# A change to a kernel

A Trainium2 kernel in raw Bass. Each change is traced through the code before it is run; then its result is given, and at the end why.

## The inputs

From the reference program:

~~~python
kernel_name = 'mk_gnn_ffn_d4_gnn_r32_202eb6'
~~~

The reference program's inputs, by name, type and shape:

~~~text
x: float32 [3125, 256]
src: int32 [50000]
dst: int32 [50000]
L0_gnn_W: float32 [256, 256]
L0_gnn_att_src: float32 [4, 64]
L0_gnn_att_dst: float32 [4, 64]
L0_gnn_bias: float32 [256]
L0_ffn_router_w: float32 [8, 256]
L0_ffn_w1: float32 [8, 256, 256]
L0_ffn_b1: float32 [8, 256]
L0_ffn_w2: float32 [8, 256, 256]
L0_ffn_b2: float32 [8, 256]
L1_gnn_W1: float32 [256, 256]
L1_gnn_a1_src: float32 [4, 64]
L1_gnn_a1_dst: float32 [4, 64]
L1_gnn_W2: float32 [256, 256]
L1_gnn_a2_src: float32 [1, 256]
L1_gnn_a2_dst: float32 [1, 256]
L1_ffn_U_i: float32 [256, 256]
L1_ffn_V_i: float32 [256, 256]
L1_ffn_b_i: float32 [256]
L1_ffn_U_f: float32 [256, 256]
L1_ffn_V_f: float32 [256, 256]
L1_ffn_b_f: float32 [256]
L1_ffn_U_c: float32 [256, 256]
L1_ffn_V_c: float32 [256, 256]
L1_ffn_b_c: float32 [256]
L1_ffn_U_o: float32 [256, 256]
L1_ffn_V_o: float32 [256, 256]
L1_ffn_b_o: float32 [256]
L2_gnn_W1: float32 [256, 256]
L2_gnn_b1: float32 [256]
L2_gnn_W2: float32 [256, 256]
L2_gnn_b2: float32 [256]
L2_gnn_W3: float32 [256, 256]
L2_gnn_b3: float32 [256]
L2_ffn_Wr: float32 [256, 8]
L2_ffn_br: float32 [8]
L2_ffn_ln_g: float32 [8, 256]
L2_ffn_ln_b: float32 [8, 256]
L2_ffn_W1: float32 [8, 256, 1024]
L2_ffn_b1: float32 [8, 1024]
L2_ffn_W2: float32 [8, 1024, 256]
L2_ffn_b2: float32 [8, 256]
L3_gnn_W: float32 [256, 256]
L3_ffn_Wg: float32 [256, 8]
L3_ffn_bg: float32 [8]
L3_ffn_W1: float32 [8, 256, 512]
L3_ffn_b1: float32 [8, 512]
L3_ffn_W2: float32 [8, 512, 256]
L3_ffn_b2: float32 [8, 256]
~~~

## The kernel

This version passes the check below. Parts that the changes do not touch are left out, as marked.

~~~python
import concourse.bass as bass
from concourse import mybir
from contextlib import ExitStack, contextmanager
N, E, D = 3125, 50000, 256
P, T = 125, 25
HUGE = 1.0e30
CAP = 3.0e38
TOL = 2.0 ** -18
EPS = 1e-5
W, FOLD, ROWE = 17, 782, 3070
SLOTS = 56
ROWS, LINE, LIST = 4 * W, 32 * 5, 96 * 5
GROUPS = [range(4 * g, min(4 * g + 4, T)) for g in range(7)]
# ... lines 14 to 18 left out
class Sig:
    def __init__(self, sem):
        self.sem, self.count, self.base = sem, 0, 0
    def by(self, k=1, times=1):
        self.count += k * times
        return self.sem, k
    def at(self, n):
        return self.sem, self.base + n
    def now(self):
        return self.sem, self.count
class Bodies:
    def __init__(self, block):
        self.block, self.given = block, set()
# ... lines 32 to 34 left out
    def tensor(self, fn):
        return self.body("tensor", self.block.tensor, fn)
    def vector(self, fn):
        return self.body("vector", self.block.vector, fn)
# ... lines 39 to 42 left out
    def sync(self, fn):
        return self.body("sync", self.block.sync, fn)
# ... lines 45 to 49 left out
class Core:
    def __init__(self, nc, a):
        self.nc, self.a = nc, a
        self.signals, self.spare, self.tensors, self.way = {}, {}, 0, "main"
    def sig(self, name, kind=""):
        key = self.way + kind, name
        if key not in self.signals:
            spare = self.spare.setdefault(self.way + kind, [])
            self.signals[key] = spare.pop() if spare else Sig(self.nc.alloc_semaphore(f"{self.way}{kind}_{name}"))
        s = self.signals[key]
        s.base = s.count
        return s
# ... lines 62 to 75 left out
    def sigs(self, name, n):
        return [self.sig(f"{name}{i}") for i in range(n)]
    def sb(self, ctx, shape, dt=f32):
        self.tensors += 1
        return ctx.enter_context(self.nc.sbuf_tensor(f"sb{self.tensors}", shape, dt))
    def bank(self, i, n=512, rows=128):
        return self.PS[0:rows, i, 0:n]
def broadcast_row(ap, parts):
    return ap.unsqueeze(0).broadcast_to([parts, ap.shape[0]])
def two_starts(e, out, src, sig):
    for lo, hi in ((0, 112), (112, P)):
        e.dma_start(out[lo:hi], src[lo:hi]).then_inc(*sig.by(16))
# ... lines 88 to 92 left out
    def __init__(self, k, ctx, src, dst, tag="ln", loaded=None):
        self.loaded = loaded
        self.src, self.dst, self.k = src, dst, k
        self.st, self.mv, self.rs = k.sb(ctx, [P, T, 6]), k.sb(ctx, [P, T, 2]), k.sb(ctx, [P, T, 2])
        self.both, self.apart = k.sb(ctx, [P, T, 2]), k.sb(ctx, [P, T])
        self.stats, self.root, self.normed = k.sig(tag + "_stats"), k.sig(tag + "_root"), k.sig(tag + "_normed")
# ... lines 99 to 105 left out
    def vector(self, e, rows=True, counted=False):
# ... lines 107 to 151 left out
    def __init__(self, k, src, XT, normed=None, banks=8):
        self.k, self.src, self.XT, self.normed, self.banks = k, src, XT, normed, banks
        self.full = k.sig("xt_full")
        self.out = [k.sig("xt_low"), k.sig("xt_high")]
# ... lines 156 to 180 left out
    def vector(self, e, beside=None):
        for g in range(7):
            e.wait_ge(*self.full.at(2 * g + 2))
            out, src = self.piece(g, 1)
            e.tensor_copy(out, src).then_inc(*self.out[1].by())
            if beside is not None:
                beside(e, GROUPS[g])
    def wait(self, e, g):
        e.wait_ge(*self.out[0].at(g + 1))
        e.wait_ge(*self.out[1].at(g + 1))
class RowsGemm:
    def __init__(self, k, turned, w, loaded):
        self.k, self.turned, self.w, self.loaded = k, turned, w, loaded
        self.full = k.sig("rows_full")
        self.out = [k.sig("rows_even"), k.sig("rows_odd")]
    def bank(self, i):
        return (6 + i) % 8
# ... lines 198 to 202 left out
        for i, ts in enumerate(PAIRS):
# ... lines 204 to 227 left out
class EdgeTable:
    def __init__(self, k, c):
        self.k, self.flat = k, k.EP.rearrange("r c -> (r c)")
# ... lines 231 to 248 left out
        self.floats, self.lasts, self.rows_set, self.counted, self.tallied, self.summed, self.placed, self.vs = (
            k.sig(s) for s in ("dst_floats", "lasts_spread", "rows_set", "begins_counted", "edges_tallied",
                               "edges_summed", "begins_placed", "vstep"))
        self.found_in = k.softs("found_in", 5)
    def sync(self, e):
        dst = self.k.a["dst"]
        e.dma_start(self.de[:, :], dst.rearrange("(p c) -> p c", p=P)).then_inc(*self.dst_in.by(16))
        e.dma_start(self.se[:, :], self.k.a["src"].rearrange("(p c) -> p c", p=P)).then_inc(*self.src_in.by(16))
# ... lines 257 to 287 left out
        rows = self.k.a["dst"].rearrange("(p c) -> p c", p=P)
# ... lines 289 to 307 left out
        vs, rec, sf, over = self.vs, self.rec, self.sf, self.over
# ... lines 309 to 345 left out
        vs, over = self.vs, self.over
# ... lines 347 to 363 left out
        k, vs, af, tot = self.k, self.vs, self.af, self.tot
# ... lines 365 to 393 left out
class Adjacency:
    FIRST, LAST = range(0, 8), range(8, W)
    def __init__(self, k, ctx, odd, id16):
# ... lines 397 to 405 left out
        self.sums_out, self.cut, self.out = k.sig("sums_out"), k.sig("field_cut"), k.sig("field_out")
# ... lines 407 to 451 left out
    def scalar_fields(self, e, t):
# ... lines 453 to 465 left out
        e.activation(self.mask[:, :], self.A[:, 0:N], ACT.Relu, bias=self.huge[:, 0:1],
                     scale=-HUGE).then_inc(*self.neg_made.by())
    def scalar_cols(self, e, t):
# ... lines 469 to 471 left out
        for g in range(7):
            js = GROUPS[g]
            e.wait_ge(*self.cols_full.at(7 * m + g + 1))
            e.activation(self.cols[:, js[0]:js[-1] + 1, :].rearrange("p t i -> p (t i)"),
                         k.bank(self.col_bank(g), len(js) * P, P), ACT.Copy).then_inc(*self.cols_out.by())
# ... lines 477 to 506 left out
    def sync(self, e, t):
        m = self.order(t)
        e.wait_ge(*self.neg_made.at(m + 1))
        two_starts(e, self.k.NEG[t], self.mask[:, :], self.neg_out)
        e.wait_ge(*self.cols_out.at(7 * (m + 1)))
        two_starts(e, self.k.ADJ16[t], self.cols[:, :, :].rearrange("p t i -> p (t i)"), self.adj_out)
# ... lines 513 to 515 left out
class InverseRoots:
    def __init__(self, k, ctx):
        self.k, self.tmp = k, k.sb(ctx, [P, T, 3])
        self.vs, self.summed, self.rooted = k.sig("root_step"), k.sig("deg_ready"), k.sig("deg_rooted")
# ... lines 520 to 528 left out
        k, tmp, vs = self.k, self.tmp, self.vs
# ... lines 530 to 534 left out
class Heads:
    def __init__(self, k, ctx, turned, WT, WN, AB, H, C, HA, SD):
        self.k, self.turned, self.H, self.C, self.HA, self.SD = k, turned, H, C, HA, SD
        self.inputs = (WT, WN, AB)
        self.n, self.terms = D + 2 * H, H * (C + 1)
        self.w, self.wn = k.sb(ctx, [128, 2, self.n]), k.sb(ctx, [128, 2, D])
        self.ab = k.sb(ctx, [128, 2, 2 * H])
        self.w_in, self.wn_in, self.ab_in = k.sig("w_in"), k.sig("wn_in"), k.sig("ab_in")
        self.wa_full, self.wa_out, self.ones_set = k.sig("wa_full"), k.sig("wa_out"), k.sig("ones_set")
        self.full, self.out, self.terms_out = k.sig("rows_full"), k.sig("rows_out"), k.sig("terms_out")
    def sync(self, e):
        for t, ap, s in zip((self.wn[:, :, :], self.ab[:, :, :], self.w[:, :, 0:D]),
                            (self.inputs[1], self.inputs[2], self.inputs[0]),
                            (self.wn_in, self.ab_in, self.w_in)):
            e.dma_start(t, ap.rearrange("(k p) n -> p k n", p=128)).then_inc(*s.by(16))
    def ones(self):
        return self.HA[:, :, 0:self.terms].rearrange("p t (h c) -> p t h c", c=self.C + 1)
    def gpsimd(self, e):
        e.memset(self.ones()[:, :, :, self.C:self.C + 1], 1.0).then_inc(*self.ones_set.by())
    def tensor_first(self, e):
        e.wait_ge(*self.wn_in.at(16))
        e.wait_ge(*self.ab_in.at(16))
        for x in range(2):
            for c in range(2):
                m = e.matmul(self.k.PS[:, 7, 64 * x:64 * x + 2 * self.H], self.wn[:, c, x * 128:x * 128 + 128],
# ... lines 560 to 562 left out
    def scalar_first(self, e):
        e.wait_ge(*self.wa_full.at(1))
        src = self.k.PS[:, 7, 0:128].rearrange("p (x n) -> p x n", x=2)[:, :, 0:2 * self.H]
# ... lines 566 to 577 stand in the diff
            for n, t in enumerate(ts):
                for h in range(2):
                    m = e.matmul(k.PS[0:P, self.banks(i) + n, 0:self.n], self.turned.XT[:, h, t * P:t * P + P],
                                 self.w[:, h, :], start=h == 0, stop=h == 1)
            m.then_inc(*self.full.by())
    def scalar(self, e):
        k = self.k
        e.wait_ge(*self.ones_set.at(1))
        for i, ts in enumerate(PAIRS):
            n, b = len(ts), self.banks(i)
            e.wait_ge(*self.full.at(i + 1))
            for x, t in enumerate(ts):
                e.activation(self.ones()[:, t, :, 0:self.C],
                             k.PS[0:P, b + x, 0:D].rearrange("p (h c) -> p h c", c=self.C), ACT.Copy)
            e.activation(self.HA[:, ts[0]:ts[0] + n, self.terms:self.terms + 2 * self.H],
                         k.PS[0:P, b:b + n, D:self.n], ACT.Copy).then_inc(*self.out.by())
    def vector(self, e):
        e.wait_ge(*self.out.at(13))
        e.tensor_copy(self.SD[:, :, :], self.HA[:, :, self.terms:self.terms + 2 * self.H]).then_inc(
            *self.terms_out.by())
class ToTable:
    def __init__(self, k, heads):
        self.k, self.heads, self.out = k, heads, k.sig("table_out")
    def sync(self, e):
        h = self.heads
        rows = self.k.HR.rearrange("(t p) c -> p t c", p=P)
        for i0, i1 in ((0, 4), (4, 7), (7, 10), (10, 12), (12, 13)):
            t0, t1 = 2 * i0, min(2 * i1, T)
            e.wait_ge(*h.out.at(i1))
            two_starts(e, rows[:, t0:t1, :], h.HA[:, t0:t1, 0:h.terms + h.H], self.out)
    def sync_end(self, e):
        e.wait_ge(*self.out.now())
def by_edges(k, HA, SD, loops, close, odd):
    nc = k.nc
    with ExitStack() as ctx:
# ... lines 613 to 621 left out
        rows, picks = ([k.sb(ctx, [ROWS, n]) for _ in range(2)] for n in (LIST, P))
        hot_rows = k.sb(ctx, [ROWS, 4 * P])
        off, mx, M = k.sb(ctx, [P, 96]), k.sb(ctx, [P, 4, 96]), k.sb(ctx, [P, 4])
        dm = k.sb(ctx, [P, 9])
        dms = [k.sb(ctx, [P, 3, 9], bf16) for _ in range(2)]
        terms, part9 = k.sb(ctx, [128, W, 9]), k.sb(ctx, [P, 9])
# ... lines 628 to 640 left out
        vs = k.sig("vstep")
# ... lines 642 to 1061 left out
class CloseFirst:
    def __init__(self, k, ctx, bias):
        self.k, self.bias = k, bias
        self.rec, self.o, self.o2 = (k.sb(ctx, [P, 4, n]) for n in (1, 64, 64))
    def signals(self, k):
        self.vs, self.o_made, self.low_made, self.low_exp = (
            k.sig(s) for s in ("vstep", "o_made", "low_made", "low_exp"))
    def vector_first(self, e, b, acc):
        vs, rec, o = self.vs, self.rec, self.o
# ... lines 1071 to 1079 left out
    def scalar(self, e, b):
        e.wait_ge(*self.o_made.at(b + 1))
        e.activation(self.o2[:, :, :], self.o[:, :, :], ACT.Relu, scale=-1.0).then_inc(*self.low_made.by())
        e.wait_ge(*self.low_made.now())
        e.activation(self.o2[:, :, :], self.o2[:, :, :], ACT.Exp, scale=-1.0).then_inc(*self.low_exp.by())
# ... lines 1085 to 1091 left out
class CloseSecond:
    def __init__(self, k, ctx, H1):
        self.H1, self.rec = H1, k.sb(ctx, [P, 4, 1])
    def signals(self, k):
        self.vs = k.sig("vstep")
    def vector_first(self, e, b, acc):
        vs, rec = self.vs, self.rec
        x = self.H1[:, b, :].rearrange("p (h c) -> p h c", c=64)
# ... lines 1100 to 1104 left out
        e.wait_ge(*vs.now())
        e.tensor_scalar(x, x, 0.0, None, ALU.max).then_inc(*vs.by())
    def scalar(self, e, b):
# ... lines 1108 to 1146 stand in the diff
            return SETS[x][0] * P, len(SETS[x]) * P
        with k.block() as block:
            @block.sync
# ... lines 1150 to 1190 stand in the diff
                    if x < 3 and j == 17:
                        spread_half(2 * x + 3)
                    e.wait_ge(*masked.at(u + 1))
                    for n in range(len(SETS[x])):
                        if j == 0 and x > 0:
                            e.wait_ge(*sums_read.at(SETS[x - 1][0] + n + 1))
                        m = e.matmul(k.PS[0:P, n, 0:257], work[u % 7][:, n * P:n * P + P], HA[:, j, 0:257],
                                     start=j == 0, stop=j == T - 1)
                    m.then_inc(*multiplied.by())
            @block.scalar
            def _(e):
                def read_half(q):
                    x, ts = halves[q]
# ... lines 1204 to 1214 stand in the diff
                        lo, n = span(x)
                        if x < 3 and j == T - 1:
                            read_half(2 * x + 2)
# ... lines 1218 to 1224 left out
                        e.activation(work[u % 7][:, 0:n], R1[:, lo:lo + n], ACT.Relu,
                                     bias=s8[:, j:j + 1]).then_inc(*relued.by())
                    if u >= 3:
                        x, j = units[u - 3]
                        lo, n = span(x)
                        w = work[(u - 3) % 7]
                        e.wait_ge(*added.at(u - 2))
# ... lines 1232 to 1251 stand in the diff
                    e.wait_ge(*sums_read.now())
                    e.tensor_scalar(rec[:, 0:n], k.PS[0:P, 0:n, 256], 1e-16, None, ALU.add).then_inc(*vs.by())
                    e.wait_ge(*vs.now())
                    e.reciprocal(rec[:, 0:n], rec[:, 0:n]).then_inc(*vs.by())
                    e.wait_ge(*vs.now())
# ... lines 1257 to 1270 stand in the diff
                        lo, n = span(x)
                        w = work[u % 7]
                        if j == 0:
                            e.wait_ge(*half_read.at(2 * x + 2))
# ... lines 1275 to 1277 left out
                            finish(x - 1)
                    if u >= 3:
                        x, j = units[u - 3]
# ... lines 1281 to 1298 stand in the diff
        self.k, nc = k, k.nc
        self.step, self.landed, self.slow = k.slow[0], k.slow[1 + k.unlisted % 3], k.slow
        k.unlisted += 1
        self.se, self.de = k.sb(ctx, [P, 400], i32), k.sb(ctx, [P, 400], i32)
        self.ioN = k.sb(ctx, [P, N])
        self.eq = k.sb(ctx, [P, N])
        self.sidx, self.didx, self.dcol = k.sb(ctx, [P, 1], i32), k.sb(ctx, [P, 1], i32), k.sb(ctx, [P, 1])
        self.hg, self.dm = k.sb(ctx, [P, 264]), k.sb(ctx, [P, 8])
        with k.block() as block:
            @block.sync
            def _(e):
                e.dma_start(self.se[:, :], k.a["src"].rearrange("(p c) -> p c", p=P)).then_inc(self.landed, 16)
                e.dma_start(self.de[:, :], k.a["dst"].rearrange("(p c) -> p c", p=P)).then_inc(self.landed, 16)
                e.wait_ge(self.landed, 32)
# ... lines 1313 to 1316 left out
    def clear(self):
        self.k.nc.gpsimd.dma_reset(range(self.slow[0].num, self.slow[3].num + 1))
        self.k.nc.multi_engine_barrier(list(mybir.ALL_ENGINES),
                                       sems_to_clear=range(self.slow[0].num, self.slow[3].num + 1))
    def chunk(self, i, gather, terms):
# ... lines 1322 to 1328 left out
        with k.block() as block:
# ... lines 1330 to 1333 left out
            def _(e):
                if gather:
                    e.indirect_dma_start(self.hg[:, :], None, k.HR,
                                         indirect(self.sidx[:, 0:1])).then_inc(self.landed, 16)
                    e.wait_ge(self.landed, 16)
                if terms:
                    e.indirect_dma_start(self.dm[:, :], None, k.DM,
                                         indirect(self.didx[:, 0:1])).then_inc(self.landed, 16)
                    e.wait_ge(self.landed, 32)
# ... lines 1343 to 1366 left out
    def rows_sum(self, rows, acc):
        nc, k = self.k.nc, self.k
        with k.block() as block:
# ... lines 1370 to 1373 left out
            def _(e):
                e.dma_start(k.HR.rearrange("(t p) c -> p t c", p=P)[:, :, 0:D], rows[:, :, :]).then_inc(self.landed, 16)
                e.wait_ge(self.landed, 16)
# ... lines 1377 to 1381 left out
    def attention(self, ctx, H, C, HA, SD, loops, acc):
        nc, k, step = self.k.nc, self.k, self.step
        wide = C + 1
        M, own = k.sb(ctx, [P, T, H]), k.sb(ctx, [P, T, H])
# ... lines 1386 to 1443 left out
        with k.block() as block:
# ... lines 1445 to 1451 left out
            def _(e):
                e.dma_start(k.DM.rearrange("(t p) c -> p t c", p=P), table[:, :, :]).then_inc(self.landed, 16)
                e.wait_ge(self.landed, 16)
# ... lines 1455 to 1465 left out
        with nc.Fori(0, 400) as i:
            self.chunk(i, True, True)
            with k.block() as block:
                @block.vector
                def _(e):
                    e.tensor_tensor(lg[:, :], self.hg[:, 260:260 + H], self.dm[:, 0:H], ALU.add).then_inc(step, 1)
# ... lines 1472 to 1493 left out
def both_ways(k, rest):
    counts = {s: s.count for spare in k.spare.values() for s in spare}
    for k.listed in (way == "listed" for way in ways(k)):
# ... lines 1497 to 1499 left out
def either(k, listed, any_order):
    (listed if k.listed else any_order)()
    k.over()
def attention_layer_one(k, HA, SD, bias):
    with ExitStack() as ctx:
        close = CloseFirst(k, ctx, bias)
        def any_order():
            with ExitStack() as c:
                acc = k.sb(c, [P, T, 260])
                slow = AnyOrder(k, c)
# ... lines 1510 to 1525 left out
def attention_layer_two(k, SD, H1):
    with ExitStack() as ctx:
        close = CloseSecond(k, ctx, H1)
        def any_order():
            with ExitStack() as c:
                acc = k.sb(c, [P, T, 260])
                slow, none = AnyOrder(k, c), k.sb(c, [P, N], f16)
                slow.attention(c, 4, 64, None, SD, False, acc)
# ... lines 1534 to 1537 left out
                with k.block() as block:
                    @block.sync
                    def _(e):
# ... lines 1541 to 1552 stand in the diff
            acc = flat[:, 0:T * 257].rearrange("p (t c) -> p t c", c=257)
            rec, o = k.sb(c, [P, T, 1]), k.sb(c, [P, D])
            slow = AnyOrder(k, c)
# ... lines 1556 to 1562 stand in the diff
                                allow_slow_non_contiguous=True).then_inc(slow.landed, 16)
                    e.wait_ge(slow.landed, 32)
            slow.clear()
            slow.attention(c, 1, 256, HB, SD, False, acc)
            with k.block() as block:
                @block.vector
                def _(e):
                    e.tensor_scalar(rec[:, :, :], acc[:, :, 256:257], 1e-16, None, ALU.add).then_inc(slow.step, 1)
                    e.wait_ge(slow.step, 1)
                    e.reciprocal(rec[:, :, :], rec[:, :, :]).then_inc(slow.step, 1)
                    for t in range(T):
                        e.wait_ge(slow.step, 2 + 2 * t)
                        e.tensor_tensor(o[:, :], acc[:, t, 0:256], rec[:, t, :].broadcast_to([P, D]),
                                        ALU.mult).then_inc(slow.step, 1)
# ... lines 1577 to 1584 stand in the diff
        XT = k.sb(c, [128, 2, N])
        norm = None
        if src is None:
            XN = k.sb(c, [P, T, D])
            x_in, bias_in = k.sigs("x_in", 5), k.sig("bias_in")
            norm = LayerNorm(k, c, k.X, XN, loaded=x_in if first else None)
            src = XN
        turned = Transposed(k, src, XT, norm.normed if norm else None)
# ... lines 1593 to 1606 stand in the diff
                        two_starts(e, k.X[:, t:t + 5, :], rows[:, t:t + 5, :], x_in[t // 5])
                    edges.sync_next(e)
                    e.dma_start(bias[:, :], broadcast_row(a["L0_gnn_bias"], P)).then_inc(*bias_in.by(16))
# ... lines 1610 to 1618 left out
            def _(e):
                heads.gpsimd(e)
                if first:
                    edges.gpsimd(e)
                    e.wait_ge(*norm.normed.at(T))
                    e.tensor_tensor(k.X[:, :, :], k.X[:, :, :], src[:, :, :], ALU.add)
            @block.tensor
            def _(e):
                if first:
                    edges.tensor_first(e)
                if norm:
                    heads.tensor_first(e)
                turned.tensor(e)
# ... lines 1632 to 1638 stand in the diff
            @block.scalar
            def _(e):
                if norm:
                    heads.scalar_first(e)
                    norm.scalar(e)
                turned.scalar(e)
# ... lines 1645 to 1650 stand in the diff
                    edges.vector_first(e)
                if norm:
                    norm.vector(e)
# ... lines 1654 to 1660 stand in the diff
L, NC = 25, 125
FREE, SHORT = 9, 16
def recurrence(k, HS, XN):
    nc = k.nc
    with ExitStack() as ctx:
        XG = k.sb(ctx, [128, L, 6, NC])
        V = k.sb(ctx, [128, 2, 6, 128])
# ... lines 1668 to 1684 left out
class Sweeps:
    def __init__(self, k, ctx, XG, HS, V):
        self.k, self.XG, self.HS, self.V = k, XG, HS, V
        self.H = [k.sb(ctx, [128, 2, NC + 1]) for _ in range(2)]
        self.C = [k.sb(ctx, [128, 2, NC + 1]) for _ in range(2)]
        self.Cs, self.Gt = k.sb(ctx, [128, 2, NC]), k.sb(ctx, [128, 6, NC])
        self.t1, self.t2, self.t3 = (k.sb(ctx, [128, 2, NC]) for _ in range(3))
        self.df, self.ft, self.go_on = k.sb(ctx, [128, 4]), k.sb(ctx, [1, 2]), k.sb(ctx, [1, 1], i32)
# ... lines 1693 to 1704 left out
    def run(self, sweeps, again):
# ... lines 1706 to 1711 left out
        def sums(n, g, count=1):
# ... lines 1713 to 1729 left out
        with k.block() as block:
            @block.tensor
            def _(e):
# ... lines 1733 to 1757 left out
                e.transpose(k.PS[0:1, 7, 0:128], df[:, 2:3], k.ident[:, :]).then_inc(gated, 1)
# ... lines 1759 to 1827 left out
def gate_inputs(k, XG, V, XN):
    nc, a = k.nc, k.a
    with ExitStack() as c:
        XT = k.sb(c, [128, 2, N])
# ... lines 1832 to 1835 left out
        turned = Transposed(k, XN, XT, norm.normed)
# ... lines 1837 to 1844 left out
        with k.block() as block:
# ... lines 1846 to 1868 left out
            def _(e):
# ... lines 1870 to 1873 left out
                for n in range(0, len(items), 2):
                    out, src, bias = views(n)
# ... lines 1876 to 1878 left out
            def _(e):
# ... lines 1880 to 1883 left out
                for n in range(1, len(items), 2):
                    out, src, bias = views(n)
# ... lines 1886 to 1891 left out
        rows = [k.sb(ctx, [128, 2, 2, 5, L]) for _ in range(3)]
# ... lines 1893 to 1921 left out
class Convolution:
    RING = 9
    GROUPS = [range(t, min(t + 4, T)) for t in range(0, T, 4)]
    JOINT = [range(0, 2), range(2, 6), range(6, 10), range(10, 13)]
    SLOT = [3, 4] + [i + 5 for i in range(2, 13)]
    def __init__(self, k, ctx, XN, weights, biases, dis, loops, HS=None, room=None):
# ... lines 1928 to 1930 left out
        self.hi, self.lo = ([k.sb(ctx, [P, T, D], f16)] for _ in range(2))
# ... lines 1932 to 1944 left out
        self.bias = [k.sb(ctx, [128, D]) for _ in biases]
# ... lines 1946 to 1952 left out
        self.sc, self.most, self.shift = k.sb(ctx, [128, n, 2]), k.sb(ctx, [128, n]), k.sb(ctx, [128, n])
# ... lines 1954 to 2080 left out
        ts = self.GROUPS[g]
# ... lines 2082 to 2201 left out
        e.activation(y, y, ACT.Relu, bias=self.columns[:, n, h:h + 1]).then_inc(*self.yt_out.by())
# ... lines 2203 to 2347 left out
        vs, sc = self.vs, self.sc
# ... lines 2349 to 2365 left out
        ts = self.GROUPS[g]
# ... lines 2367 to 2427 left out
    def __init__(self, k, ctx, Y):
        self.k, self.Y = k, Y
        self.XT, self.HS = k.sb(ctx, [128, 2, N]), k.sb(ctx, [P, T, D])
# ... lines 2431 to 2480 left out
def recurrence_and_convolutions(k, XN):
    with ExitStack() as c:
        room = k.sb(c, [128, T * D])
        HS = room[:, 0:2 * N].rearrange("p (s x c) -> p s x c", s=L, x=2)
# ... lines 2485 to 2492 left out
def convolutions(k, XN, HS, room):
# ... lines 2494 to 2498 left out
    def any_order():
        with ExitStack() as c:
            Y = k.sb(c, [P, T, D])
# ... lines 2502 to 2523 left out
def last_convolution(k, XN):
# ... lines 2525 to 2528 left out
    def any_order():
        with ExitStack() as c:
            Y = k.sb(c, [P, T, D])
# ... lines 2532 to 2543 left out
    def __init__(self, k, ctx, hid, W1, W2, CC, scale):
        self.k, self.hid, self.W1, self.W2, self.CC = k, hid, W1, W2, CC
        self.nh, self.width = hid // 128, hid // 128 + (4 if scale else 0)
        self.expert = k.sb(ctx, [128, SLOTS], i32)
        self.source, self.target = k.sb(ctx, [128, SLOTS], i32), k.sb(ctx, [128, SLOTS], i32)
        self.weight = [k.sb(ctx, [P, T]) for _ in range(2)]
        self.L, self.O1, self.O2, self.K = (k.sb(ctx, [P, T, 8]) for _ in range(4))
        self.s1, self.b2s = k.sb(ctx, [P, T, 1]), k.sb(ctx, [128, 8, D])
        self.w1, self.w2 = k.sb(ctx, [128, 8, 2, hid]), k.sb(ctx, [128, 8, self.nh, D])
        self.consts = k.sb(ctx, [128, 8, self.width])
        self.w1_in, self.w2_in, self.con_in, self.b2_in = (
            k.sig(x) for x in ("w1_in", "w2_in", "con_in", "b2_in"))
    def sync(self, e, b2):
        e.dma_start(self.consts[:, :, :], self.CC.rearrange("(e p) w -> p e w", p=128)).then_inc(*self.con_in.by(16))
        e.dma_start(self.b2s[:, :, :].rearrange("p e n -> p (e n)"),
                    broadcast_row(b2.rearrange("e n -> (e n)"), 128)).then_inc(*self.b2_in.by(16))
        for x in range(8):
            e.dma_start(self.w1[:, x, :, :],
                        self.W1[x].rearrange("(k p) n -> p k n", p=128)).then_inc(*self.w1_in.by(16))
        self.sync_w2(e, range(4 if self.hid == 1024 else 8))
# ... lines 2564 to 2573 left out
    def signals(self):
        self.ws, self.logits_made, self.logits_exp = (
            self.k.sig(x) for x in ("weight_step", "router_logits", "router_exp"))
# ... lines 2577 to 2618 left out
    def __init__(self, k, ctx, turned, Wr, bias, keep):
        self.k, self.turned, self.Wr, self.bias, self.keep = k, turned, Wr, bias, keep
        self.wr, self.br = k.sb(ctx, [128, 2, 128]), k.sb(ctx, [P, 8])
        self.K, self.R, self.io, self.s1 = keep.K, k.sb(ctx, [P, T, 8]), k.sb(ctx, [P, 8]), keep.s1
        self.wr_in, self.br_in, self.numbered = k.sig("wr_in"), k.sig("br_in"), k.sig("numbered")
        self.vs, self.full = k.sig("vstep"), k.sig("logits_full")
    def sync(self, e):
        e.dma_start(self.wr[:, :, 0:8], self.Wr.rearrange("(k p) n -> p k n", p=128)).then_inc(*self.wr_in.by(16))
        if self.bias is not None:
            e.dma_start(self.br[:, :], broadcast_row(self.bias, P)).then_inc(*self.br_in.by(16))
# ... lines 2629 to 2631 left out
    def tensor(self, e, g):
        if g == 0:
            e.wait_ge(*self.wr_in.at(16))
            e.wait_ge(*self.numbered.at(1))
        self.turned.wait(e, g)
        for t in GROUPS[g]:
            for h in range(2):
                m = e.matmul(self.k.PS[0:P, 6, 8 * t:8 * t + 128], self.turned.XT[:, h, t * P:t * P + P],
                             self.wr[:, h, :], start=h == 0, stop=h == 1)
        m.then_inc(*self.full.by())
    def best(self, e, src, out):
        vs, K, s1 = self.vs, self.K, self.s1
# ... lines 2644 to 2655 left out
        vs, R, L, O1, O2 = self.vs, self.R, self.keep.L, self.keep.O1, self.keep.O2
# ... lines 2657 to 2669 left out
class Placed:
    def __init__(self, k, ctx, keep, room, free):
# ... lines 2672 to 2687 left out
        self.gs, self.vs, self.tri_set = k.sig("gstep"), k.sig("vstep"), k.sig("tri_set")
# ... lines 2689 to 2703 left out
    def tensor(self, e):
        flat = self.sel[:, :, :].rearrange("p t n -> p (t n)")
# ... lines 2706 to 2717 left out
    def scalar(self, e):
        e.wait_ge(*self.number_set.at(1))
        e.activation(self.hot_q[:, 0, :, :], self.hot_q[:, 0, :, :], ACT.Copy,
                     scale=self.part[0:P, 0:1]).then_inc(*self.part_set.by())
    def vector(self, e):
        k, vs, keep, te, place, tmp, sf = (self.k, self.vs, self.keep, self.te, self.place, self.tmp, self.sf)
# ... lines 2724 to 2807 left out
def experts(k, keep, room, hid, scale, norm, out):
    nc = k.nc
    nh, nb, width = keep.nh, (hid + 511) // 512, keep.width
    with ExitStack() as ctx:
# ... lines 2812 to 2815 left out
        flat, taken = room[:, :, :].rearrange("p t d -> p (t d)"), [0]
# ... lines 2817 to 2819 left out
        rows = [take(D) for _ in range(4)]
# ... lines 2821 to 2840 left out
        with k.block() as block:
# ... lines 2842 to 2906 left out
            def _(e):
                keep.loaded(e)
                value = {}
                for i in range(SLOTS + 2):
                    n = i
                    if n < SLOTS:
# ... lines 2913 to 2924 left out
                        src = k.PS[:, 7 * (n % 2), 0:256]
# ... lines 2926 to 2963 left out
def mixture(k, XW, made, hid, W1, Wr, bias, norm, b2, CC, W2, residual, twice,
            out=None):
    nc, a = k.nc, k.a
    with ExitStack() as ctx:
        keep = Keep(k, ctx, hid, a[W1], a[W2], a[CC], twice)
        with ExitStack() as c:
            XN, XT = XW[0:P, :, :], keep.turned_rows(c)
            first = None if made else LayerNorm(k, c, k.X, XN)
            turned = Transposed(k, XN, XT, first.normed if first else None, banks=6)
# ... lines 2973 to 3032 left out
def program(nc, a):
    k = Core(nc, a)
    with ExitStack() as top:
        k.ADJ16 = nc.dram_tensor("adj16", (T, P, N), f16).ap()
        k.NEG = nc.dram_tensor("neg", (T, P, N), bf16).ap()
        k.HR = nc.dram_tensor("features", (N, 264), f32).ap()
        k.DM = nc.dram_tensor("maxima", (N, 8), f32).ap()
        k.LIN = [nc.dram_tensor(f"edge_terms{i}", (ROWS * LINE + LIST - LINE,), f32).ap() for i in range(2)]
        k.PICK = nc.dram_tensor("row_picks", (ROWS, N), f32).ap()
        k.XR = nc.dram_tensor("rows_x", (N, D), f32).ap()
        k.ROOT = nc.dram_tensor("degree_roots", (N,), f32).ap()
        k.YT = nc.dram_tensor("rows_y", (2 * N + P + SLOTS * 128, D), f32).ap()
# ... lines 3045 to 3051 stand in the diff
        k.X = k.sb(top, [P, T, D])
        k.ident, k.ones, k.epsc = k.sb(top, [128, 128]), k.sb(top, [128, 128]), k.sb(top, [128, 1])
        k.deg, k.dis0, k.dis1 = (k.sb(top, [P, T]) for _ in range(3))
        k.redo = k.sb(top, [1, 1], i32)
        k.at = k.sb(top, [128, T], i32)
# ... lines 3057 to 3064 left out
        def rest():
# ... lines 3066 to 3072 left out
            with ExitStack() as c0:
                H1 = k.sb(c0, [P, T, D])
                with ExitStack() as c:
                    SD = k.sb(c, [P, T, 8])
                    with ExitStack() as c1:
                        HA = k.sb(c1, [P, T, 268])
                        gat_stage(k, None, None, "L1_gnn_W1T", "L1_gnn_W1", "L1_gnn_AB1", 4, 64, HA, SD)
                    attention_layer_two(k, SD, H1)
# ... lines 3081 to 3088 stand in the diff
                mixture(k, XN, True, 1024, "L2_ffn_W1", "L2_ffn_Wr", "L2_ffn_br", "plain", "L2_ffn_b2", "L2_ffn_C",
                        "L2_ffn_W2", False, True)
            with ExitStack() as c:
                XN = k.sb(c, [128, T, D])
# ... lines 3093 to 3139 left out
~~~

## The check

Each version is built for the chip and then run in the instruction-level simulator with its race detector on. The run must end, and the outputs must be finite and agree with the reference within bounds. A version can fail by a data race, a semaphore race, a deadlock, NaN or inf, wrong values, a read of memory that it has not written, or a refusal by the build. The simulator fills memory that was never written with NaN and refuses most reads of bytes that still belong to an earlier tile.

## Change 1, to the kernel above

~~~diff
--- before.py
+++ after.py
@@ -566,12 +566,14 @@
         e.activation(self.w[:, :, D:self.n], src, ACT.Copy).then_inc(*self.wa_out.by())
     def banks(self, i):
         return (6 + 2 * i) % 8
-    def tensor(self, e):
+    def tensor(self, e, ahead=None):
         k = self.k
         e.wait_ge(*self.w_in.at(16))
         for i, ts in enumerate(PAIRS):
             if i < 4:
                 self.turned.wait(e, 3 + i)
+                if ahead:
+                    e.wait_ge(*ahead.source_out.at(min(7, 2 * i + 2)))
             else:
                 self.turned.wait(e, 6)
                 e.wait_ge(*self.out.at(i - 3))
@@ -1108,39 +1110,115 @@
         pass
     def vector_second(self, e, b):
         pass
-SETS = [range(0, 7), range(7, 13), range(13, 19), range(19, 25)]
+SETS = [range(0, 6), range(6, 12), range(12, 18), range(18, 25)]
 class Counts:
-    SLOTS = [0, 7, 0, 7]
+    SLOTS = [0, 6, 0, 6]
     def __init__(self, k, ctx):
         self.k, self.flat = k, k.sb(ctx, [P, 13 * N + 1], f16)
         self.ADS = self.flat[:, 0:13 * N].rearrange("p (n c) -> p n c", c=N)
-        self.early, k.early.count = k.early, 0
+        self.early = k.early
+        for s in k.early:
+            s.count = 0
     def load(self, e, x, sig):
         for n, t in enumerate(SETS[x]):
             two_starts(e, self.ADS[:, self.SLOTS[x] + n, :], self.k.ADJ16[t], sig)
     def of(self, x, j):
         return self.ADS[:, self.SLOTS[x]:self.SLOTS[x] + len(SETS[x]), j * P:j * P + P]
-    def sync(self, e):
-        for x in range(2):
-            self.load(e, x, self.early)
-def dense_attention(k, counts, HA, SD, H1):
+    def sync(self, e, x):
+        self.load(e, x, self.early[x])
+class Ahead:
+    FIRST = SETS[0]
+    def __init__(self, k, ctx, H1):
+        self.k = k
+        flat = H1[:, :, :].rearrange("p t d -> p (t d)")
+        self.SR, self.R1 = flat[:, 0:N], flat[:, N:2 * N]
+        self.M, self.c1, self.c2, self.s2, self.s8 = (k.sb(ctx, [P, T]) for _ in range(5))
+        self.negs = [k.sb(ctx, [P, N], bf16) for _ in range(3)]
+    def beside(self, heads, turned):
+        self.heads, self.turned = heads, turned
+        self.signals()
+    def signals(self):
+        k = self.k
+        self.neg_in, self.neg_used = k.sigs("neg_in", 3), k.sig("neg_used")
+        self.source_full, self.source_out = k.sig("source_rows_full"), k.sig("source_rows_out")
+        self.vs, self.own_set = k.sig("ahead_step"), k.sig("own_terms_set")
+        self.own_full, self.own_out = k.sig("own_rows_full"), k.sig("own_rows_out")
+    def sync(self, e, bs):
+        for b in bs:
+            if b >= 3:
+                e.wait_ge(*self.neg_used.at(b - 2))
+            two_starts(e, self.negs[b % 3][:, :], self.k.NEG[b], self.neg_in[b % 3])
+    def bank(self, g):
+        return (6 + g) % 8
+    def tensor_source(self, e):
+        for g, ts in enumerate(GROUPS):
+            self.turned.wait(e, min(6, 3 + g // 2))
+            n = len(ts) * P
+            for h in range(2):
+                m = e.matmul(self.k.PS[0:P, self.bank(g), 0:n],
+                             self.heads.w[:, h, D:D + 1].broadcast_to([128, P]),
+                             self.turned.XT[:, h, 500 * g:500 * g + n], start=h == 0, stop=h == 1)
+            m.then_inc(*self.source_full.by())
+    def tensor_own(self, e):
+        e.wait_ge(*self.own_set.at(1))
+        for g, ts in enumerate(GROUPS):
+            for x, t in enumerate(ts):
+                m = e.matmul(self.k.PS[0:P, g, x * P:x * P + P], self.c1[:, t:t + 1].broadcast_to([P, P]),
+                             self.k.ident[0:P, 0:P], start=True, stop=True)
+            m.then_inc(*self.own_full.by())
+    def scalar_own(self, e):
+        heads = self.heads
+        e.wait_ge(*heads.out.at(13))
+        s, d = (heads.HA[:, :, heads.terms + x] for x in range(2))
+        e.activation(self.s8[:, :], s, ACT.Copy, scale=0.8)
+        e.activation(self.s2[:, :], s, ACT.Copy, scale=0.2)
+        e.activation(self.c1[:, :], d, ACT.Copy, scale=0.8).then_inc(*self.own_set.by())
+        for g, ts in enumerate(GROUPS):
+            n = len(ts) * P
+            e.wait_ge(*self.own_full.at(g + 1))
+            e.activation(self.R1[:, ts[0] * P:ts[0] * P + n], self.k.bank(g, n, P),
+                         ACT.Copy).then_inc(*self.own_out.by())
+    def vector_source(self, e):
+        for g, ts in enumerate(GROUPS):
+            n = len(ts) * P
+            e.wait_ge(*self.source_full.at(g + 1))
+            e.tensor_copy(self.SR[:, ts[0] * P:ts[0] * P + n],
+                          self.k.bank(self.bank(g), n, P)).then_inc(*self.source_out.by())
+        e.wait_ge(*self.source_out.now())
+    def maximum(self, e, b, landed):
+        e.wait_ge(*self.neg_in[b % 3].at(landed))
+        e.tensor_tensor_reduce(out=self.negs[b % 3][:, :], in0=self.SR, in1=self.negs[b % 3][:, :], scale=1.0,
+                               scalar=-HUGE, op0=ALU.subtract, op1=ALU.max,
+                               accum_out=self.M[:, b:b + 1]).then_inc(*self.neg_used.by())
+    def vector_terms(self, e, x, seen, SD, vs, done):
+        lo, hi = SETS[x][0], SETS[x][-1] + 1
+        m, c, dx = self.M[:, lo:hi], self.c2[:, lo:hi], SD[:, lo:hi, 1]
+        e.wait_ge(*self.neg_used.at(seen))
+        e.tensor_tensor(c, m, dx, ALU.add).then_inc(*vs.by())
+        e.wait_ge(*vs.now())
+        e.scalar_tensor_tensor(m, c, 0.2, c, ALU.mult, ALU.max).then_inc(*vs.by())
+        e.wait_ge(*vs.now())
+        m = e.scalar_tensor_tensor(c, dx, 0.2, m, ALU.mult, ALU.subtract)
+        if done is not None:
+            m.then_inc(*done.by())
+    def vector(self, e, SD):
+        for b in self.FIRST:
+            self.maximum(e, b, 32 * (b // 3 + 1))
+        self.heads.vector(e)
+        e.wait_ge(*self.heads.terms_out.at(1))
+        self.vector_terms(e, 0, len(self.FIRST), SD, self.vs, None)
+def dense_attention(k, counts, ahead, HA, SD, H1):
     nc = k.nc
     with ExitStack() as ctx:
-        M, c1, c2, s2, s8, sc = (k.sb(ctx, [P, T]) for _ in range(6))
-        s, d = SD[:, :, 0], SD[:, :, 1]
-        flat = H1[:, :, :].rearrange("p t d -> p (t d)")
-        SR, R1 = flat[:, 0:N], flat[:, N:2 * N]
+        ahead.signals()
+        R1, c2, s2, s8, held = ahead.R1, ahead.c2, ahead.s2, ahead.s8, len(SETS[0])
         R2 = [k.sb(ctx, [P, 7 * P]) for _ in range(2)]
-        negs = [k.sb(ctx, [P, N], bf16) for _ in range(3)]
         work = [k.sb(ctx, [P, 7 * P]) for _ in range(7)]
         rec = k.sb(ctx, [P, 7])
         units = [(x, j) for x in range(4) for j in range(T)]
-        rows = [(v, g) for v in range(2) for g in GROUPS]
         halves = [(x, ts) for x in range(4) for ts in (SETS[x][0:4], SETS[x][4:])]
-        ads_in, neg_in, neg_used = k.sigs("ads_in", 2), k.sigs("neg_in", 3), k.sig("neg_used")
-        vs, terms_set, max_set = k.sig("vstep"), k.sig("terms_set"), k.sig("max_set")
-        rows_full, rows_read, half_full, half_read = (
-            k.sig(x) for x in ("rows_full", "rows_read", "half_full", "half_read"))
+        ads_in, vs, max_set = k.sigs("ads_in", 2), k.sig("vstep"), k.sig("max_set")
+        half_full, half_read = k.sig("half_full"), k.sig("half_read")
         relued, added, exped, masked = (k.sig(x) for x in ("relued", "added", "exped", "masked"))
         multiplied, sums_read = k.sig("multiplied"), k.sig("tiles_out")
         def span(x):
@@ -1150,41 +1228,32 @@
             def _(e):
                 def load_masks(bs):
                     for b in bs:
-                        if b >= 3:
-                            e.wait_ge(*neg_used.at(b - 2))
-                        two_starts(e, negs[b % 3][:, :], k.NEG[b], neg_in[b % 3])
-                load_masks(range(0, 16))
+                        if b >= held + 3:
+                            e.wait_ge(*ahead.neg_used.at(b - held - 2))
+                        two_starts(e, ahead.negs[b % 3][:, :], k.NEG[b], ahead.neg_in[b % 3])
+                load_masks(range(held, held + 3))
+                counts.sync(e, 1)
+                load_masks(range(held + 3, 15))
                 e.wait_ge(*masked.at(T))
                 counts.load(e, 2, ads_in[0])
-                load_masks(range(16, 22))
+                load_masks(range(15, 21))
                 e.wait_ge(*masked.at(2 * T))
                 counts.load(e, 3, ads_in[1])
-                load_masks(range(22, T))
+                load_masks(range(21, T))
             @block.tensor
             def _(e):
                 def spread_half(q):
                     x, ts = halves[q]
-                    if q % 2 == 0:
-                        e.wait_ge(*max_set.at(x + 1))
-                    if q == 0:
-                        e.wait_ge(*rows_read.at(8))
-                    else:
+                    if q % 2 == 0 and x > 0:
+                        e.wait_ge(*max_set.at(x))
+                    if q > 0:
                         e.wait_ge(*half_read.at(q))
                     for n, t in enumerate(ts):
                         m = e.matmul(k.PS[0:P, 7, n * P:n * P + P], c2[:, t:t + 1].broadcast_to([P, P]),
                                      k.ident[0:P, 0:P], start=True, stop=True)
                     m.then_inc(*half_full.by())
-                e.wait_ge(*terms_set.at(1))
-                for n, (v, ts) in enumerate(rows):
-                    if n >= 8:
-                        e.wait_ge(*rows_read.at(n - 7))
-                    for x, t in enumerate(ts):
-                        m = e.matmul(k.PS[0:P, n % 8, x * P:x * P + P], (sc, c1)[v][:, t:t + 1].broadcast_to([P, P]),
-                                     k.ident[0:P, 0:P], start=True, stop=True)
-                    m.then_inc(*rows_full.by())
                 spread_half(0)
                 spread_half(1)
-                e.wait_ge(*rows_read.at(14))
                 for u, (x, j) in enumerate(units):
                     if x < 3 and j == 15:
                         spread_half(2 * x + 2)
@@ -1204,11 +1273,6 @@
                     lo, n = 4 * P * (q % 2), len(ts) * P
                     e.wait_ge(*half_full.at(q + 1))
                     e.activation(R2[x % 2][:, lo:lo + n], k.bank(7, n, P), ACT.Copy).then_inc(*half_read.by())
-                for n, (v, ts) in enumerate(rows):
-                    e.wait_ge(*rows_full.at(n + 1))
-                    lo, m = ts[0] * P, len(ts) * P
-                    e.activation((SR, R1)[v][:, lo:lo + m], k.bank(n % 8, m, P), ACT.Copy).then_inc(*rows_read.by())
-                e.wait_ge(*rows_read.at(14))
                 for u in range(len(units) + 3):
                     if u < len(units):
                         x, j = units[u]
@@ -1232,20 +1296,6 @@
                         e.activation(w[:, 0:n], w[:, 0:n], ACT.Exp, bias=s2[:, j:j + 1]).then_inc(*exped.by())
             @block.vector
             def _(e):
-                def maximum(b):
-                    e.wait_ge(*neg_in[b % 3].at(32 * (b // 3 + 1)))
-                    e.tensor_tensor_reduce(out=negs[b % 3][:, :], in0=SR, in1=negs[b % 3][:, :], scale=1.0,
-                                           scalar=-HUGE, op0=ALU.subtract, op1=ALU.max,
-                                           accum_out=M[:, b:b + 1]).then_inc(*neg_used.by())
-                def maxima_terms(x):
-                    lo, hi = SETS[x][0], SETS[x][-1] + 1
-                    m, c, dx = M[:, lo:hi], c2[:, lo:hi], SD[:, lo:hi, 1]
-                    e.wait_ge(*neg_used.at(hi))
-                    e.tensor_tensor(c, m, dx, ALU.add).then_inc(*vs.by())
-                    e.wait_ge(*vs.now())
-                    e.scalar_tensor_tensor(m, c, 0.2, c, ALU.mult, ALU.max).then_inc(*vs.by())
-                    e.wait_ge(*vs.now())
-                    e.scalar_tensor_tensor(c, dx, 0.2, m, ALU.mult, ALU.subtract).then_inc(*max_set.by())
                 def finish(x):
                     n = len(SETS[x])
                     e.wait_ge(*multiplied.at(T * (x + 1)))
@@ -1257,14 +1307,6 @@
                     for i, t in enumerate(SETS[x]):
                         e.scalar_tensor_tensor(k.X[:, t, :], k.PS[0:P, i, 0:256], rec[:, i:i + 1], k.X[:, t, :],
                                                ALU.mult, ALU.add).then_inc(*sums_read.by())
-                e.tensor_copy(sc[:, :], s)
-                e.tensor_scalar(c1[:, :], d, 0.8, None, ALU.mult)
-                e.tensor_scalar(s8[:, :], s, 0.8, None, ALU.mult)
-                e.tensor_scalar(s2[:, :], s, 0.2, None, ALU.mult).then_inc(*terms_set.by())
-                e.wait_ge(*rows_read.at(7))
-                for b in SETS[0]:
-                    maximum(b)
-                maxima_terms(0)
                 for u in range(len(units) + 3):
                     if u < len(units):
                         x, j = units[u]
@@ -1281,18 +1323,18 @@
                         lo, n = span(x)
                         w = work[(u - 3) % 7]
                         e.wait_ge(*exped.at(u - 2))
-                        if u == 3:
-                            e.wait_ge(*counts.early.now())
-                        if j == 0 and x >= 2:
-                            e.wait_ge(*ads_in[x - 2].at(32 * len(SETS[x])))
+                        if j == 0:
+                            e.wait_ge(*(counts.early + ads_in)[x].now())
                         v = w[:, 0:n].rearrange("p (t i) -> p t i", i=P)
                         e.scalar_tensor_tensor(v, v, CAP, counts.of(x, j), ALU.min, ALU.mult).then_inc(*masked.by())
                     if u < len(units):
                         x, j = units[u]
-                        if x < 3 and j in (1, 4, 7, 10, 13, 16):
-                            maximum(SETS[x + 1][j // 3])
+                        if x < 3:
+                            for b in SETS[x + 1]:
+                                if j == 1 + (15 * (b - SETS[x + 1][0])) // (len(SETS[x + 1]) - 1):
+                                    ahead.maximum(e, b, 32 * ((b - held) // 3 + 1))
                         if x < 3 and j == 17:
-                            maxima_terms(x + 1)
+                            ahead.vector_terms(e, x + 1, SETS[x + 1][-1] + 1 - held, SD, vs, max_set)
                 finish(3)
 class AnyOrder:
     def __init__(self, k, ctx):
@@ -1541,12 +1583,12 @@
                         for x in range(2):
                             for t in SETS[x]:
                                 e.dma_start(k.ADJ16[t], none[:, :]).then_inc(slow.landed, 16)
-                        e.wait_ge(slow.landed, 16 * 13)
+                        e.wait_ge(slow.landed, 16 * 12)
                 slow.clear()
                 close.signals(k)
                 close_all(k, close, acc)
         either(k, lambda: by_edges(k, None, SD, False, close, 1), any_order)
-def attention_layer_three(k, counts, HB, SD, H1):
+def attention_layer_three(k, counts, ahead, HB, SD, H1):
     def any_order():
         with ExitStack() as c:
             flat = counts.flat[:, 0:2 * T * 257].bitcast(f32)
@@ -1556,7 +1598,7 @@
             with k.block() as block:
                 @block.sync
                 def _(e):
-                    e.wait_ge(*counts.early.now())
+                    e.wait_ge(*counts.early[0].now())
                     rows = k.HR.rearrange("(t p) c -> p t c", p=P)
                     e.dma_start(rows[:, :, 0:257], HB[:, :, 0:257]).then_inc(slow.landed, 16)
                     e.dma_start(rows[:, :, 260:261], SD[:, :, 0:1],
@@ -1577,8 +1619,8 @@
                         e.wait_ge(slow.step, 3 + 2 * t)
                         e.tensor_tensor(k.X[:, t, :], k.X[:, t, :], o[:, :], ALU.add).then_inc(slow.step, 1)
             slow.clear()
-    either(k, lambda: dense_attention(k, counts, HB, SD, H1), any_order)
-def gat_stage(k, bias, src, WT, WN, AB, H, C, HA, SD, counts=None):
+    either(k, lambda: dense_attention(k, counts, ahead, HB, SD, H1), any_order)
+def gat_stage(k, bias, src, WT, WN, AB, H, C, HA, SD, counts=None, ahead=None):
     first = bias is not None
     nc, a = k.nc, k.a
     with ExitStack() as c:
@@ -1593,14 +1635,20 @@
         heads = Heads(k, c, turned, a[WT], a[WN], a[AB], H, C, HA, SD)
         table = ToTable(k, heads) if H == 4 else None
         edges = EdgeTable(k, c) if first else None
+        if ahead:
+            ahead.beside(heads, turned)
         with k.block() as block:
             @block.sync
             def _(e):
                 if first:
                     edges.sync(e)
                 heads.sync(e)
+                if ahead:
+                    ahead.sync(e, range(0, 3))
                 if counts:
-                    counts.sync(e)
+                    counts.sync(e, 0)
+                if ahead:
+                    ahead.sync(e, range(3, len(SETS[0])))
                 if first:
                     rows = a["x"].rearrange("(t p) d -> p t d", p=P)
                     for t in range(0, T, 5):
@@ -1632,7 +1680,11 @@
                 if not norm:
                     turned.wait(e, 3)
                     heads.tensor_first(e)
-                heads.tensor(e)
+                if ahead:
+                    ahead.tensor_source(e)
+                heads.tensor(e, ahead)
+                if ahead:
+                    ahead.tensor_own(e)
                 if first:
                     e.wait_ge(*heads.out.at(13))
                     edges.tensor_second(e)
@@ -1645,6 +1697,8 @@
                 if not norm:
                     heads.scalar_first(e)
                 heads.scalar(e)
+                if ahead:
+                    ahead.scalar_own(e)
             @block.vector
             def _(e):
                 if first:
@@ -1654,7 +1708,11 @@
                 turned.vector(e)
                 if first:
                     edges.vector_second(e)
-                heads.vector(e)
+                if ahead:
+                    ahead.vector_source(e)
+                    ahead.vector(e, SD)
+                else:
+                    heads.vector(e)
                 if first:
                     edges.vector_third(e)
     k.over()
@@ -3045,7 +3103,7 @@
         k.EP = nc.dram_tensor("table", (ROWE, W * 4), f32).ap()
         k.loop = [nc.alloc_semaphore(s) for s in ("gated", "acted", "stepped")]
         k.slow = [nc.alloc_semaphore(s) for s in ("slow_step", "slow_landed0", "slow_landed1", "slow_landed2")]
-        k.early = Sig(nc.alloc_semaphore("counts_early"))
+        k.early = [Sig(nc.alloc_semaphore(s)) for s in ("counts_early", "later_counts_early")]
         k.first_out = [Sig(nc.alloc_semaphore(s)) for s in ("first_neg_out", "first_adj_out")]
         k.unlisted = 0
         k.PS = top.enter_context(nc.psum_tensor("ps", [128, 8, 512], f32))
@@ -3081,8 +3139,9 @@
                 with ExitStack() as c:
                     HB, SD = k.sb(c, [P, T, 259]), k.sb(c, [P, T, 2])
                     counts = Counts(k, c)
-                    gat_stage(k, None, H1, "L1_gnn_W2T", "L1_gnn_W2", "L1_gnn_AB2", 1, 256, HB, SD, counts)
-                    attention_layer_three(k, counts, HB, SD, H1)
+                    ahead = Ahead(k, c, H1) if k.listed else None
+                    gat_stage(k, None, H1, "L1_gnn_W2T", "L1_gnn_W2", "L1_gnn_AB2", 1, 256, HB, SD, counts, ahead)
+                    attention_layer_three(k, counts, ahead, HB, SD, H1)
             with ExitStack() as c:
                 XN = k.sb(c, [128, T, D])
                 recurrence_and_convolutions(k, XN[0:P, :, :])
~~~

### Trace

1. Hunks in order.
 - `Heads.tensor` gains `ahead` and waits on `source_out`.
 - `SETS` goes from lengths 7,6,6,6 to 6,6,6,7, `SLOTS` follows, and `k.early` becomes a list of two.
 - `Ahead` is new: SR and R1 inside H1, the columns M, c1, c2, s2, s8, three `negs`, and their signals.
 - `dense_attention` loses its row spreading (`rows_full`, `rows_read`, `terms_set`), its first maxima and those buffers.
 - Its sync and vector bodies are renumbered by `held` = 6.
 - `any_order` waits for 16*12, and layer three waits on `early[0]`.
 - `gat_stage` calls `ahead` on sync, tensor, scalar and vector.
 - `program` allocates two early semaphores and `Ahead` when `k.listed`.

2. PSUM in `gat_stage`. `tensor_source` uses bank (6+g)%8: 6, 7, 0, 1, 2, 3, 4. Its wait is `turned.wait(e, min(6, 3 + g // 2))`: 3, 3, 4, 4, 5, 5, 6. `Heads.banks(i)` pairs the same banks with the same waits: i=0 takes 6 and 7 after group 3, i=1 takes 0 and 1 after group 4. `Heads.tensor` then waits for `source_out` 2, 4, 6, 7, which are exactly the vector reads of banks 6-7, 0-1, 2-3 and 4. `tensor_own` takes banks 0 to 6 after `own_set`, which the scalar engine raises after `heads.out.at(13)`, so every reader of those banks has finished. The banks are ordered.

3. Does writing SR into H1 hit transposes that still read H1? SR is flat 0:3125, inside tiles 0 to 12. The first write follows `source_full`, whose matmul follows `turned.wait(3)`, and groups 0 to 3 are tiles 0 to 15, already transposed and evacuated. R1 is flat 3125:6250, tiles 12 to 24, written after `own_full`, itself after all 13 head outputs. Closed by those waits.

4. Operands of `tensor_source`. Column D of `heads.w` is written by `scalar_first`, which raises `wa_out`. The PE wait for `wa_out` is not in the printed `Heads.tensor`; lines 560 to 562 of `tensor_first`, which comes earlier on the PE queue, are left out. The old `Heads.tensor` read the same column through `self.w[:, h, :]` from the same queue position. The product gives s by column on all 125 partitions, which is what the old spread of `sc` gave. N is 500 or 125, within one bank.

5. Masks. In `gat_stage`, b=0..5 wait for `neg_in` 32 and then 64, and loads 3 to 5 wait for `neg_used` 1 to 3. In the dense block `ahead.signals()` takes new bases. b=6 waits `at(32)`; b=9 is loaded after `neg_used.at(1)`, raised by b=6, the last user of the same buffer. With length 6 the maxima fall at j=1, 4, 7, 10, 13, 16; with length 7 at 1, 3, 6, 8, 11, 13, 16. `vector_terms` waits for 6, 12 and 19, and the counts agree. Sync order: masks 9 to 14 need `neg_used` up to 6, raised at x=0, j=16; then `masked.at(25)`; then b=15 needs 7, raised at x=1, j=1. No cycle there. Whether the earlier stores to NEG are complete at the new, earlier load rests on left-out lines.

6. Counts. Slots 0-5, 6-11, 0-5 and 6-12 fill 13 exactly. `early[0].now()` is 192, `early[1].now()` is 192 from the sync body written first, and the last load gives 7*32=224. The reload of slots 0 to 5 follows `masked.at(25)`, and that of 6 to 12 follows `masked.at(50)`. The any-order count 6+6=12 matches `16 * 12`.

7. Space in `gat_stage`, bytes per partition: X 25600, H1 25600, HB 25900, SD 200, counts 81252, negs 18750, five columns 500, XT 25000, w and wn 4112, ab 16, ident and ones 1024, small top tiles about 400. That is about 208354 against about 212992 (208 KiB usable, by the Trainium skill's page on SBUF). The left-out allocations decide the remainder, so no refusal can be shown.

8. `spread_half` in the dense block. q=0 needs no wait, since c2 for set 0 comes from the previous block. For x=1 it waits `max_set.at(1)`, raised by `vector_terms(1)`. The half sizes are 4 and 2 tiles, or 4 and 3 for x=3, which fit bank 7 and R2 of 875 columns.

9. The change of `SETS` also reaches unchanged PE lines: `for n in range(len(SETS[x]))` with `if j == 0 and x > 0: e.wait_ge(*sums_read.at(SETS[x - 1][0] + n + 1))`. For x=1, n runs 0 to 5 and the waits are 1 to 6, against 6 increments from `finish(0)`. For x=2 they are 7 to 12, against 12. For x=3 the length is 7: `SETS[2][0]` is 12, so the waits are 13 to 19.

10. How many increments can exist by then? `finish(x)` raises `sums_read` once per tile of `SETS[x]`: 6+6+6 = 18 after `finish(2)`. The nineteenth comes only from `finish(3)`, which starts with `e.wait_ge(*multiplied.at(T * (x + 1)))`, that is 100. `multiplied` is raised by the PE at the end of each unit, and unit 75 (x=3, j=0) is stuck at n=6, so it stands at 75. Under the old lengths 7,6,6,6 no set was longer than its predecessor, so the wait never went past the available count.

11. Can anything else supply 19? The signal is private to this block (`k.sig("tiles_out")`, base set at creation), and its only `by()` among the printed lines is in `finish`. The scalar and vector engines run on until the `work` ring is held by unmasked or unmultiplied units, then stop too. The wait forms a true cycle: PE needs `finish(3)`, and `finish(3)` needs the PE.

12. Weighing. Steps 2, 3, 5 and 6 close; NEG ordering and space are possible faults resting on unseen lines. The cycle in steps 9 and 10 holds on every schedule of the listed way. The forecast is a hang at x=3, j=0, n=6, with PE waiting for `sums_read` 19 while only 18 can arrive.

Verdict before the run: it deadlocks (chance of passing: 4 in 100).

### Result

The version deadlocked.

~~~text
DeadlockException: Deadlock detected!
simulate(): machine quiescent with 64 timeline(s) still parked — deadlock:
  core 0 I-19799: parked on SemWait { wait: SyncWait { sync_type: semaphore, id: 150, ant_name: Some("main_begins_placed"), wait_mode: sem_ge_imm, wait_value: Some(60), wait_reg: None }, receive_overhead_ns: 29 }
  core 0 I-20326: parked on SemWait { wait: SyncWait { sync_type: semaphore, id: 149, ant_name: Some("main_edges_summed"), wait_mode: sem_ge_imm, wait_value: Some(289), wait_reg: None }, receive_overhead_ns: 8 }
[cut]
~~~

## Trying a fix

Steps 9 and 10 hold: the PE waits for `sums_read` 19 while `finish(2)` leaves 18. The message's waits, 60 on `main_begins_placed` and 289 on `main_edges_summed`, may be on reused semaphores with carried bases; the cut text does not tie either to `tiles_out`.

~~~diff
--- before.py
+++ after.py
@@ -1263,5 +1263,5 @@
                     for n in range(len(SETS[x])):
                         if j == 0 and x > 0:
-                            e.wait_ge(*sums_read.at(SETS[x - 1][0] + n + 1))
+                            e.wait_ge(*sums_read.at(min(SETS[x - 1][0] + n + 1, SETS[x][0])))
                         m = e.matmul(k.PS[0:P, n, 0:257], work[u % 7][:, n * P:n * P + P], HA[:, j, 0:257],
                                      start=j == 0, stop=j == T - 1)
~~~

For x=3 the waits become 13 to 18 and then 18 again, all supplied by `finish(2)`, so unit 75 can run. Bank 6 has no earlier user in this block, because sets 0 to 2 fill banks 0 to 5. The mask, count and maxima counts close on recounting. The remaining risk is a race or an ordering fault that the hang hid, such as the earlier NEG loads, whose stores rest on left-out lines. Chance of passing: 82 in 100.

The patched version passed the check.

The pass confirms that capping the wait at `SETS[x][0]` clears the hang; the patched version was not run on a chip. The patch cures the fault and gives up no overlap: at x=3, n=6 it only repeats the wait for 18 that n=5 has already passed. The feared race on the earlier NEG loads, a guess at left-out lines, did not show in the simulator. The check found no other fault.

## Why change 1 failed

The rule comes from the code: a wait cannot exceed the increments that can precede it, and `finish` raises `sums_read` once per tile of the previous sets. The old lengths 7, 6, 6, 6 protected the same lines, since no set was longer than its predecessor. A chip (not run) would hang too; the Trainium skill's page on hangs lists an unsatisfiable semaphore wait as a usual cause.

The trace in hindsight. The forecast was right. Step 9 decided it by running the unchanged PE wait under the new lengths, and step 10 recounted the available increments.

Steps 4, 5 and 7 rest partly on left-out lines: the PE wait for `wa_out`, the completion of the NEG stores, and the remaining allocations. The patched version differs from the failing one only in the target of the PE wait, so it has the same lines there. Its build and simulator pass show that the space suffices and that the detector found no race on NEG or on the `heads.w` column. That settles nothing about a chip.

To carry over. When a change alters the lengths of consecutive sets, recompute each unchanged wait that indexes the previous set by the current set's counter, and compare its largest value with the increments that can occur before it.
